# A change to a kernel

A Trainium2 kernel in raw Bass. Each change is traced through the code before it is run; then its result is given, and at the end why.

## The inputs

From the reference program:

~~~python
kernel_name = 'mk_gnn_ffn_d2_gnn_r8_1fa3ff'
~~~

The reference program's inputs, by name, type and shape:

~~~text
x: float32 [3750, 512]
src: int32 [60000]
dst: int32 [60000]
edge_type_8: int32 [60000]
edge_weight: float32 [60000]
L0_gnn_Wfc: float32 [8, 64, 512]
L0_gnn_Wa: float32 [8, 128]
L0_gnn_w1: float32 [256, 512]
L0_gnn_b1: float32 [256]
L0_gnn_w2: float32 [512, 256]
L0_gnn_b2: float32 [512]
L0_gnn_ln_g: float32 [512]
L0_gnn_ln_b: float32 [512]
L0_ffn_gate_weight: float32 [512, 16]
L0_ffn_w1: float32 [16, 512, 512]
L0_ffn_b1: float32 [16, 512]
L0_ffn_w2: float32 [16, 512, 512]
L0_ffn_b2: float32 [16, 512]
L1_gnn_W: float32 [512, 512]
L1_gnn_a_src: float32 [8, 64]
L1_gnn_a_dst: float32 [8, 64]
L1_gnn_et_emb: float32 [8, 8]
L1_gnn_ln_gamma: float32 [512]
L1_gnn_ln_beta: float32 [512]
L1_ffn_Wr: float32 [8, 512]
L1_ffn_br: float32 [8]
L1_ffn_W1: float32 [8, 512, 256]
L1_ffn_b1: float32 [8, 256]
L1_ffn_W2: float32 [8, 256, 512]
L1_ffn_b2: float32 [8, 512]
~~~

## The kernel

This version passes the check below. Parts that the changes do not touch are left out, as marked.

~~~python
from contextlib import ExitStack
import concourse.bass as bass
from concourse import mybir
F32 = mybir.dt.float32
BF16 = mybir.dt.bfloat16
I32 = mybir.dt.int32
ALU = mybir.AluOpType
ACT = mybir.ActivationFunctionType
AX = mybir.AxisListType.X
P = 128
N = 3750
D = 512
KC = D // P
NT = -(-N // P)
NPAD = NT * P
H, DH = 8, 64
E = 60000
CH = 16
GE = 256
J = GE // P
GC = 15
CL = GC * GE
EPAD = CH * CL
NG = EPAD // GE
NGR = -(-E // GE)
SB = 2 * GE
TBLK = 5
HD = D // 2
GS = GC - 2 * TBLK
SBT = 6
LEAD = 4
DR = 5
PICKS = CH * TBLK
PICKS_BEFORE = (3, 0)
TURNS_AT = ({**{22 + 3 * n: ("d", n) for n in range(GC - 1)}, 72: ("d", GC - 1), **{m: ("g", i) for i, m in enumerate((4, 9, 14, 38, 54))}},
            {**{4 + 4 * n: ("d", n) for n in range(GC - 1)}, 78: ("d", GC - 1), **{m: ("g", i) for i, m in enumerate((2, 7, 21, 37, 53))}})
OH = 4
HT = NT // 2
STEPS = NGR + NT - 1
HEAD = 6
MS = 4
# ... lines 42 to 48 stand in the diff
AHEAD = 3
PAD_DST = NPAD - 1
EPS = 1e-5
BIG = 1.0e30
TB = 3
NB = NT // TB
BT = TB * P
DFF0 = 256
E0 = 16
CAP = N // E0 * 2
Q0 = 4
# ... lines 60 to 63 left out
CB = 6
NEVER = 9999.0
assert TBLK * 2 + GS == GC and all(len(a) == GC + GS for a in TURNS_AT) and HT * H <= P and HT * 2 == NT
assert NT % TB == 0 and MT % TB == 0 and NT % CB == 0 and OS <= MS < HEAD and J == 2 and PQ * Q0 == CAP and NG >= NGR and P * CH * GC * J == EPAD
class Chain:
    def __init__(self, eng, sem):
        self.eng, self.sem, self.base, self.k, self.i, self.per = eng, sem, 0, 0, None, 0
# ... lines 71 to 82 left out
def wait_here(eng, sem, value, passed):
    eng.wait_ge(sem, value)
    eng.sem_inc(passed, 1)
def bcast_last(ap, n):
    return ap.unsqueeze(len(ap.shape)).to_broadcast([*ap.shape, n])
class Core:
    pass
def setup(k):
    nc = k.nc
    with ExitStack() as ctx:
        sem = lambda n: nc.alloc_semaphore(name="setup_" + n)
# ... lines 94 to 102 left out
        with nc.Block() as block:
            @block.gpsimd
            def _(pool):
                chain = Chain(pool, pool_chain)
                g = nc.gpsimd
                iota = lambda out, pattern, base=0, up=0: g.iota(out, pattern=pattern, base=base, channel_multiplier=up, allow_small_or_imprecise_dtypes=True)
                g.iota(gate_i[:, :], pattern=[[0, 1]], base=0, channel_multiplier=1)
                iota(k.steps[:, :], [[1, STEPS]])
                iota(k.node[:, :], [[P, NT]], up=1)
                iota(q7[:, :], [[0, CH], [1, H]])
                iota(spread_at[:, :], [[1, HT * H + P]], base=-HT * H)
                g.memset(one_i[:, :], 1)
                chain(g.iota(shifts[:, :], pattern=[[-1, 30]], base=29, channel_multiplier=0))
                pool.sem_inc(consts_ready, 1)
# ... lines 117 to 124 left out
            def _(dve):
# ... lines 126 to 128 left out
                v.memset(k.zero_bf[:, :], 0.0)
                dve.wait_ge(consts_ready, 1)
                v.tensor_single_scalar(pmod_i[:, 0:1], gate_i[:, :], H - 1, ALU.bitwise_and)
                chain(v.tensor_single_scalar(pmod_i[:, 1:2], gate_i[:, :], 3, ALU.logical_shift_right))
                v.tensor_copy(k.iota_bf[:, :], k.iota)
                v.tensor_copy(k.pid[:, :], gate_i[:, :])
                v.tensor_copy(k.lanes[:, 0:1], gate_i[:, :])
                v.tensor_scalar(k.lanes[:, 1:2], k.node[:, 0:1], float(P), None, ALU.add)
                v.tensor_tensor(k.bits[:, :], one_i[:, :], shifts[:, :], ALU.logical_shift_left)
                v.tensor_scalar(k.valid[:, :], k.node[:, :], float(N), None, ALU.is_lt)
                chain(v.tensor_copy(pmod[:, :], pmod_i[:, :]))
                v.tensor_scalar(k.spread[:, :], spread_at[:, :], pmod[:, 0:1], None, ALU.is_equal)
                v.tensor_copy(k.kind[:, :], pmod[:, 0:1])
                v.tensor_copy(k.half_tile[:, 0:1], pmod[:, 1:2])
                v.tensor_scalar(k.half_tile[:, 1:2], pmod[:, 1:2], float(HT), None, ALU.add)
                v.tensor_scalar(k.head_sel[:, :], k.iota[:, 0:H], pmod[:, 0:1], None, ALU.is_equal)
                v.tensor_scalar(k.head_sel_t[:, :], q7[0:H, :], k.pid[0:H, 0:1], None, ALU.is_equal)
                v.tensor_scalar(k.chunk_sel[:, 1:CH + 1], k.iota[:, 0:CH], pmod[:, 1:2], None, ALU.is_equal)
def normalise(k, out, t):
    return k.nc.vector.tensor_scalar(out, k.x[:, t, :], k.mv[:, t, 0:1], k.rstd[:, bass.ds(t, 1)], ALU.subtract, ALU.mult)
def front(k, name, layer, I, w_dram, a_src_dram, a_dst_dram):
    nc = k.nc
    slope = 0.01 if layer == 0 else 0.2
    with ExitStack() as ctx:
        sem = lambda n: nc.alloc_semaphore(name=name + n)
# ... lines 154 to 157 left out
        spread_out = k.alpha
        wide = sb("wide", [P, CL + 2], F32)
# ... lines 160 to 170 left out
        ck, cmp, freed, steps_f = (k.alpha[:, n * STEPS:(n + 1) * STEPS] for n in range(4))
        steps_i = k.alpha[:, 4 * STEPS:6 * STEPS].bitcast(I32).rearrange("p (a n) -> p a n", a=2)
        kt, kg, g256 = k.alpha[:, 6 * STEPS:6 * STEPS + NT], k.alpha[:, 6 * STEPS + NT:6 * STEPS + 2 * NT], k.alpha[:, 7 * STEPS:8 * STEPS]
        S = TBLK * SB
# ... lines 175 to 182 left out
        hn_t = lambda c, at: (k.alpha[:, at] if c == KC - 1 else edge[:, c, at])
# ... lines 184 to 235 left out
        with nc.Block() as block:
            @block.sync
            def _(sp):
                def load_x(b):
                    rows = I["x"] if layer == 0 else k.x_rows
                    last = NT // SBT - 1
                    full = SBT - 1 if layer == 0 and b == last else SBT
                    sp.dma_start(k.x[:, b * SBT:b * SBT + full, :],
                                 rows[b * SBT * P:(b * SBT + full) * P, :].rearrange("(t p) d -> p t d", p=P)).then_inc(x_loaded[b], 16)
                    if layer == 0 and b == last:
# ... lines 246 to 262 left out
                for c in range(CH):
                    rows = slice(c * H, (c + 1) * H)
                    if layer == 0:
                        sp.dma_start(wide[rows, :].bitcast(I32), I["dst_list"][c * CL:(c + 1) * CL + 2].partition_broadcast(H)).then_inc(wide_loaded, 16)
                    else:
                        sp.dma_start(wide[rows, 0:CL], I["weight_list"][c * CL:(c + 1) * CL].partition_broadcast(H)).then_inc(wide_loaded, 16)
# ... lines 269 to 305 left out
            def _(pool):
                def pick(i):
                    for j in range(J):
                        for c in range(CH):
# ... lines 310 to 313 left out
                            pool.indirect_dma_start(picked[:, at:at + H], None, k.src_scores[:, :],
                                                    bass.IndirectOffsetOnAxis(k.src_chunks[:, n:n + 1], 0)).then_inc(gathered[i * J + j], 16)
# ... lines 316 to 328 left out
                for n in range(NT):
                    if n % 8 == 4:
                        pool.wait_ge(scattered, 16 * n)
                    pool.indirect_dma_start(k.first_scores[:, :], bass.IndirectOffsetOnAxis(k.first_edge[:, n:n + 1], 0),
# ... lines 333 to 338 left out
            def _(dve):
# ... lines 340 to 385 left out
                dst = wide[:, :].bitcast(I32)
                def make_bounds(step):
                    if step == 0:
                        dve.wait_ge(wide_loaded, 16 * CH)
                        chain(v.tensor_tensor(bounds[:, PREV, :], dst[:, 0:CL], dst[:, 1:CL + 1], ALU.is_equal))
                    elif step == 1:
                        chain(v.tensor_tensor(bounds[:, NEXT, :], dst[:, 2:CL + 2], dst[:, 1:CL + 1], ALU.is_equal))
# ... lines 393 to 398 left out
                def count_ends(t):
                    chain(v.tensor_scalar(cmp[:, 0:NGR - 1], g256[:, 0:NGR - 1], incl[:, t:t + 1], 0.0, ALU.is_lt, ALU.add, accum_out=kt[:, t:t + 1]))
                def count_steps(t):
                    v.scalar_tensor_tensor(freed[0:1, 0:NGR], k.steps[0:1, 0:NGR], kg[0:1, t:t + 1], freed[0:1, 0:NGR], ALU.is_ge, ALU.add)
                    chain(v.scalar_tensor_tensor(ck, k.steps[:, :], kt[:, t:t + 1], ck, ALU.is_gt, ALU.add))
                if layer == 0:
# ... lines 405 to 407 left out
                    v.tensor_scalar(upper, src_i, float(HT * P), None, ALU.is_ge)
                    chain(v.tensor_single_scalar(part_i[:, 1, :], src_i, 7, ALU.logical_shift_right))
                    v.scalar_tensor_tensor(split[:, 0, :], upper, float(P), part_i[:, 0, :], ALU.mult, ALU.add)
                    chain(v.scalar_tensor_tensor(split[:, 1, :], upper, -float(HT), part_i[:, 1, :], ALU.mult, ALU.add))
                    dve.sem_inc(parts_ready, 1)
                    v.tensor_single_scalar(part_i[:, 0, :], dst_i, P - 1, ALU.bitwise_and)
                    chain(v.tensor_single_scalar(part_i[:, 1, :], dst_i, 7, ALU.logical_shift_right))
                    chain(v.tensor_copy(lo_hi, part_i))
                    lanes = k.ps[7][:, 0:P]
                    chain(v.tensor_copy(lanes, k.iota))
                    for b in range(NOH):
# ... lines 419 to 421 left out
                        v.tensor_tensor(oh_lo[:, b % 2], bcast_last(lo_hi[:, 0, at], P), lanes.unsqueeze(1).to_broadcast([P, TO, P]), ALU.is_equal)
                        v.tensor_tensor(oh_hi[:, b % 2], bcast_last(lo_hi[:, 1, at], NT), lanes[:, 0:NT].unsqueeze(1).to_broadcast([P, TO, NT]),
                                        ALU.is_equal).then_inc(onehots_made, 1)
                    dve.wait_ge(onehots_used, NOH)
                    chain(v.tensor_copy(hist, k.ps[5][:, 0:NT]))
                    dve.sem_inc(hist_ready, 1)
                    v.tensor_scalar(empty, hist, 0.0, None, ALU.is_equal)
                    v.tensor_scalar(dump, k.node[:, :], float(EPAD), None, ALU.add)
# ... lines 430 to 438 left out
                    dve.sem_inc(first_ready, 1)
                else:
                    dve.wait_ge(kinds_loaded, 16 * CH + 16)
                    v.tensor_tensor(by_kind[:, :, :], et[:, :].unsqueeze(1).to_broadcast([P, CH, H]), bcast_last(k.chunk_sel[:, 1:CH + 1], H), ALU.mult)
                    chain(v.tensor_scalar(e[:, :], e[:, :].bitcast(I32), k.kind[:, 0:1], None, ALU.is_equal))
                    dve.sem_inc(kinds_ready, 1)
                    dve.wait_ge(wide_loaded, 16 * CH)
                    for m in range(MP):
                        at = piece(m)
                        dve.wait_ge(kinds_spread, m + 1)
                        v.scalar_tensor_tensor(wide[:, at], k.ps[5 + m % 2][:, 0:at.stop - at.start], 1.0, wide[:, at], ALU.add, ALU.mult).then_inc(mod_read, 1)
# ... lines 450 to 452 left out
                if layer == 0:
                    v.memset(ck, 0.0)
                    v.tensor_scalar(freed, k.steps[:, :], 3.0, None, ALU.add)
                    chain(v.tensor_scalar(g256, k.steps[:, :], float(GE), float(GE), ALU.mult, ALU.add))
                for m in range(PICKS + 1):
# ... lines 458 to 466 left out
                    if m < PICKS:
# ... lines 468 to 472 left out
                        for half in range(2):
                            ins = v.tensor_scalar(onehot[:, m % OH, half, :], row_slots[c % 2][:, 0, b * SB:(b + 1) * SB], k.lanes[:, half:half + 1], None, ALU.is_equal)
                        ins.then_inc(onehot_ready, 1)
                    if m >= 1:
                        c, b, u = (m - 1) // TBLK, (m - 1) % TBLK, (m - 1) % 2
                        if b == 0:
                            dve.wait_ge(tiles_loaded[c % 2], c // 2 * 16 + 16)
                        if m >= 3:
                            dve.wait_ge(block_done, m - 2)
                        dve.wait_ge(selected, m)
                        v.scalar_tensor_tensor(masked[0:HT * H, u, :], row_slots[c % 2][0:HT * H, 1, b * SB:(b + 1) * SB], k.half_tile[0:HT * H, 0:1],
# ... lines 484 to 497 stand in the diff
                    pe.wait_ge(hn_ready, n + 1)
                    if n >= 2:
                        pe.wait_ge(hn_t_ready, n - 1)
                    for c in range(KC):
                        mm = nc.tensor.transpose(k.ps[n % 2][:, c * P:(c + 1) * P], hn[:, n % 2, c * P:(c + 1) * P], k.ident[:, :])
                    mm.then_inc(hn_turned, 1)
                def score(g):
                    tiles = group_tiles(g)
                    pe.wait_ge(hn_t_ready, tiles[-1] + 1)
                    if g >= 2:
                        pe.wait_ge(s_taken, g - 1)
# ... lines 509 to 577 left out
                for m in range(PICKS + 1):
                    if m < PICKS:
# ... lines 580 to 582 left out
                        for part in range(3):
                            for half in range(2):
                                mm = nc.tensor.matmul(k.ps[5 + m % 2][0:HT * H, :], parts[:, part, half, :], onehot[:, m % OH, half, :],
                                                      start=(part == 0 and half == 0), stop=(part == 2 and half == 1))
# ... lines 587 to 596 left out
            def _(act):
# ... lines 598 to 604 left out
                def take_scores(g):
# ... lines 606 to 611 left out
                    nc.scalar.copy(s_t[:, g % 2, 0:w_], k.ps[2 + g % 2][0:2 * H, 0:w_]).then_inc(s_taken, 1)
                root(0)
                root(1)
                for n in range(NT):
# ... lines 616 to 620 left out
                    nc.scalar.copy(edge[:, :, at], turned_x[:, 0:KC - 1, :])
                    nc.scalar.copy(k.alpha[:, at], turned_x[:, KC - 1, :]).then_inc(hn_t_ready, 1)
# ... lines 623 to 626 left out
                for n in range(NT):
# ... lines 628 to 632 left out
                    nc.scalar.copy(z[:, n % 2, :], k.ps[3 + n % 2][:, :]).then_inc(z_copied, 1)
# ... lines 634 to 638 left out
                for m, (kind, n) in enumerate(turn_order):
# ... lines 640 to 645 left out
                    nc.scalar.copy(out, k.ps[0][:, 0:GE]).then_inc(turn_copied, 1)
                    if kind == "d" and n + DR < GC:
                        load_dst(n + DR)
                for b in range(TBLK):
                    act.wait_ge(block_done, (CH - 1) * TBLK + b + 1)
                    nc.scalar.copy(e[:, b * SB:(b + 1) * SB], sums[b])
# ... lines 652 to 654 left out
        av = k.alpha[:, :].rearrange("p (c g j h) -> p c g j h", c=CH, g=GC, j=J)
        TURNS = GC * J
        TR = PT
        with nc.Block() as block:
# ... lines 659 to 662 left out
            def _(dve):
# ... lines 664 to 696 left out
                if layer == 1:
                    chain(v.tensor_tensor(e[:, :], e[:, :], wide[:, 0:CL], ALU.mult))
# ... lines 699 to 733 left out
def aggregate(k, name, layer):
    nc = k.nc
    with ExitStack() as ctx:
        sem = lambda n: nc.alloc_semaphore(name=name + n)
        sb = lambda n, s, d: ctx.enter_context(nc.sbuf_tensor(name + n, s, d))
        zg = sb("zg", [P, SLOTS, J, D], F32)
        msg = sb("msg", [P, MS, J * 2, HW], F32)
        onehot = sb("onehot", [P, OS - 1, J, P], F32)
        spare = [a[:, :, :].rearrange("p t h -> p (t h)")[:, 0:P] for a in (k.s_src, k.s_dst)]
        lanes_of = lambda m, j: onehot[:, m, j, :] if m < OS - 1 else spare[j]
        prepared, msg_ready, summed, evicted, cleared, chain_sem = (
# ... lines 745 to 761 stand in the diff
                    g = act.value_load(k.step_group[0:1, bass.ds(n, 1)], min_val=0, max_val=NGR - 1)
                    act.wait_ge(summed, n + (HEAD - MS + 1))
                    coef = k.alpha[:, bass.ds(g * (J * H), J * H)]
                    nc.scalar.copy(msg[:, n % MS, :, HD:HW], coef.rearrange("p (u h) -> p u h", u=J * 2))
                    nc.scalar.copy(scale[n % COEF], coef).then_inc(prepared, 1)
                act.sem_inc(evicted, 1)
                act.sem_inc(msg_ready, 2)
                act.wait_ge(cleared, 1)
                prepare(0)
                prepare(1)
                for n in range(STEPS):
                    evict(n)
# ... lines 774 to 780 stand in the diff
                for g in range(NGR):
                    r = g % SLOTS
                    if g >= SLOTS:
                        pool.wait_ge(slot_free, g - SLOTS + 1)
                    for j in range(J):
                        n = g * J + j
                        if n >= IN_FLIGHT:
                            f, i = divmod(n - IN_FLIGHT, J)
                            pool.wait_ge(gathered[f % SLOTS][i], (f // SLOTS + 1) * 16)
                        pool.indirect_dma_start(zg[:, r, j, :], None, k.z_rows[:, :],
                                                bass.IndirectOffsetOnAxis(k.src_groups[:, n:n + 1], 0)).then_inc(gathered[r][j], 16)
            @block.sync
            def _(sp):
                def free(n):
                    steps = sp.value_load(k.group_freed[0:1, n:n + 1], min_val=3, max_val=STEPS + 2)
                    sp.wait_ge(msg_ready, steps)
                    sp.sem_inc(slot_free, 1)
                for g in range(NGR):
                    for j in range(J):
                        sp.wait_ge(gathered[g % SLOTS][j], (g // SLOTS + 1) * 16)
                    sp.sem_inc(group_ready, 1)
                    if AHEAD <= g < AHEAD + NGR - SLOTS:
                        free(g - AHEAD)
# ... lines 804 to 810 stand in the diff
                    m = n % MS
                    g = dve.value_load(k.step_group[0:1, n:n + 1], min_val=0, max_val=NGR - 1)
                    dve.wait_ge(summed, n + 1 + HEAD - OS)
                    for j in range(J):
                        v.tensor_scalar(lanes_of(n % OS, j), lanes, k.step_base[:, n:n + 1],
                                        k.dst_groups[:, bass.ds(g * J + j, 1)], ALU.add, ALU.is_equal)
                    dve.wait_ge(prepared, n + 1)
                    dve.wait_ge(group_ready, g + 1)
                    z = zslots[:, bass.ds(g & (SLOTS - 1), 1), :].rearrange("p a (u h d) -> p (a u) h d", h=H // 2, d=DH)
                    v.tensor_tensor(msg[:, m, :, 0:HD].rearrange("p u (h d) -> p u h d", d=DH), z,
                                    bcast_last(scale[n % COEF].rearrange("p (u h) -> p u h", u=J * 2), DH), ALU.mult).then_inc(msg_ready, 1)
                chain = Chain(dve, chain_sem)
                dve.wait_ge(evicted, STEPS + 3)
                den = k.acc_all[:, 2:, HD:HW]
                inv = k.den_inv[:, :].rearrange("p (u h) -> p u h", h=H // 2)
                if layer == 0:
                    chain(v.tensor_scalar(inv, den, 1e-30, None, ALU.max))
                else:
                    chain(v.tensor_scalar(inv, den, 1e-10, None, ALU.add))
# ... lines 830 to 839 stand in the diff
                pe.sem_inc(summed, HEAD)
# ... lines 841 to 854 stand in the diff
    return a.rearrange("p t (a n) -> p (t a) n", a=2)
def tile_moments(k, chain, mv, stat, src):
    v = k.nc.vector
    for j in range(TB):
        ins = v.bn_stats(stat[:, j, :], src[:, j, :])
    chain(ins)
    for j in range(TB):
        ins = v.bn_aggr(mv[:, j, :], stat[:, j, :])
    return ins
def add_branch(k, dve, chain, n, res, mv, std, std_ready, gain, offset):
    v = k.nc.vector
# ... lines 866 to 885 left out
def renorm(k, act, n, xn, shift, x_ready, xn_ready):
    act.wait_ge(x_ready, n + 1)
    for j in range(TB):
        t = n * TB + j
        ins = k.nc.scalar.activation(xn[:, j, :], k.x[:, t, :], ACT.Identity, bias=shift[:, t:t + 1], scale=k.rstd[:, t:t + 1])
    ins.then_inc(xn_ready, 1)
def finish_layer0(k, I):
    nc = k.nc
    name = "fin0_"
    with ExitStack() as ctx:
        sem = lambda n: nc.alloc_semaphore(name=name + n)
# ... lines 897 to 907 left out
        room = k.alpha[:, :]
# ... lines 909 to 922 left out
        with nc.Block() as block:
# ... lines 924 to 940 left out
            def _(dve):
                v = nc.vector
                chain = Chain(dve, chain_sem)
                def divide(n):
                    a = node_sums(k, n * TB, TB).rearrange("p u (h d) -> p u h d", d=DH)
                    inv = k.den_inv[:, n * (TB * H):(n + 1) * (TB * H)].rearrange("p (u h) -> p u h", h=H // 2)
                    v.tensor_tensor(a, a, bcast_last(inv, DH), ALU.mult).then_inc(g_ready, 1)
# ... lines 948 to 953 left out
                def receive(n):
                    a = node_sums(k, n * TB, TB)
                    dve.wait_ge(y_turned, n * TB + TB)
                    chain(v.tensor_tensor(res.rearrange("p t (a n) -> p t a n", a=2), a.rearrange("p (t a) n -> p t a n", a=2),
                                          rowp[:, 0, :].rearrange("p (a n) -> p a n", a=2).unsqueeze(1).to_broadcast([P, TB, 2, HD]), ALU.add))
# ... lines 959 to 984 left out
            def _(act):
                chain = Chain(act, act_chain)
                def norm(n):
                    for j in range(TB):
                        t = n * TB + j
                        ins = nc.scalar.activation(hn[:, n % 2, j, :], k.x[:, t, :], ACT.Identity, bias=shift1[:, t:t + 1], scale=k.rstd[:, t:t + 1])
                    ins.then_inc(hn_ready, 1)
                def expo(n):
                    act.wait_ge(g_ready, n + 1)
                    chain(nc.scalar.activation(halves(ex[:, :, :]), node_sums(k, n * TB, TB), ACT.Relu, scale=-1.0))
                    nc.scalar.activation(ex[:, :, :], ex[:, :, :], ACT.Exp, scale=-1.0).then_inc(ex_ready, 1)
                def take(turned, n, out, at):
                    for j in range(TB):
                        act.wait_ge(turned, n * TB + (j + 1))
                        nc.scalar.copy(out[:, :, j * P:(j + 1) * P], k.ps[(at + j) % 2][:, :].rearrange("p (c n) -> p c n", c=KC)).then_inc(turn_copied, 1)
# ... lines 1000 to 1100 left out
def finish_layer1(k, I):
    nc = k.nc
    name = "fin1_"
    with ExitStack() as ctx:
        sem = lambda n: nc.alloc_semaphore(name=name + n)
# ... lines 1106 to 1110 left out
        x_t = k.alpha[:, 0:KC * BT].rearrange("p (c n) -> p c n", c=KC)
        zeros = k.alpha[:, KC * BT:KC * BT + D]
# ... lines 1113 to 1122 left out
        with nc.Block() as block:
# ... lines 1124 to 1139 left out
            def _(dve):
# ... lines 1141 to 1143 left out
                dve.sem_inc(shift_ready, 1)
                for n in range(NB):
                    a = node_sums(k, n * TB, TB)
                    heads = a.rearrange("p u (h d) -> p u h d", d=DH)
                    inv = k.den_inv[:, n * (TB * H):(n + 1) * (TB * H)].rearrange("p (u h) -> p u h", h=H // 2)
                    chain(v.tensor_tensor(heads, heads, bcast_last(inv, DH), ALU.mult))
# ... lines 1150 to 1162 left out
            def _(act):
                def norm(n):
                    for j in range(TB):
                        t = n * TB + j
                        ins = nc.scalar.activation(hn[:, n % 2, j, :], k.x[:, t, :], ACT.Identity, bias=shift[:, t:t + 1], scale=k.rstd[:, t:t + 1])
                    ins.then_inc(hn_ready, 1)
                def take(n):
                    if n > 0:
                        act.wait_ge(scored, n)
                    for j in range(TB):
                        act.wait_ge(x_turned, n * TB + (j + 1))
                        nc.scalar.copy(x_t[:, :, j * P:(j + 1) * P], k.ps[j][:, :].rearrange("p (c n) -> p c n", c=KC)).then_inc(turn_copied, 1)
# ... lines 1175 to 1210 left out
def choose_tokens(k, I):
    nc = k.nc
    name = "choose_"
    with ExitStack() as ctx:
        sem = lambda n: nc.alloc_semaphore(name=name + n)
# ... lines 1216 to 1238 left out
        with nc.Block() as block:
# ... lines 1240 to 1248 left out
            def _(dve):
# ... lines 1250 to 1254 left out
                v.tensor_tensor(logits[:, :, :], logits[:, :, :], bcast_last(red[:, :], E0), ALU.subtract).then_inc(to_act, 1)
# ... lines 1256 to 1262 left out
                chain(v.tensor_tensor(by_expert, logits[:, :, :], bcast_last(red[:, :], E0), ALU.mult))
                chain(v.tensor_tensor(by_expert, by_expert, bcast_last(k.valid[:, :], E0), ALU.mult))
                chain(v.tensor_tensor(by_expert, by_expert, bcast_last(vm1[:, :], E0), ALU.add))
# ... lines 1266 to 1270 left out
                with dve.Fori(0, 15) as b:
                    chain.enter(b, per)
                    bits = step_bits[:, bass.ds(b, 1), :].rearrange("p a d -> p (a d)")
                    low = step_bits[:, bass.ds(b, 1), 0:1].rearrange("p a d -> p (a d)").to_broadcast([P, E0])
                    chain(v.tensor_tensor(cand[:, :, :], thr[:, :].unsqueeze(1).to_broadcast([P, 3, E0]), bcast_last(bits, E0), ALU.bitwise_or))
                    chain(v.tensor_tensor(at_least[:, :, :, :], aff[:, :, :].unsqueeze(1).to_broadcast([P, 3, E0, NT]),
                                          bcast_last(cand[:, :, :].bitcast(F32), NT), ALU.is_ge))
                    chain(v.tensor_reduce(count[:, :, :], at_least[:, :, :, :], AX, ALU.add))
                    dve.sem_inc(to_pe, 1)
                    dve.wait_ge(from_pe, b + 1)
                    chain(v.tensor_scalar(flag[:, :, :], k.ps[0][:, 0:3 * E0].rearrange("p (d e) -> p d e", d=3), float(CAP), None, ALU.is_ge))
# ... lines 1282 to 1285 left out
                level = bcast_last(thr[:, :].bitcast(F32), NT)
                v.tensor_tensor(sel[:, 0, :, :], aff[:, :, :], level, ALU.is_gt)
                chain(v.tensor_tensor(sel[:, 1, :, :], aff[:, :, :], level, ALU.is_equal))
                dve.sem_inc(to_pe, 1)
# ... lines 1290 to 1300 left out
                chain(v.tensor_tensor(incl[:, 1], incl[:, 1], bcast_last(count[:, 0, :], NT), ALU.add))
# ... lines 1302 to 1313 left out
                chain(v.tensor_scalar(tmp_q, pos[:, :, :], float(PQ), None, ALU.is_ge))
                for q in range(2, Q0):
                    chain(v.scalar_tensor_tensor(tmp_q, pos[:, :, :], float(q * PQ), tmp_q, ALU.is_ge, ALU.add))
                v.tensor_tensor(in_quarter[:, :, :, :].rearrange("p e t q -> p (e t) q"), bcast_last(flat(tmp_q), Q0),
                                k.iota[:, 0:Q0].unsqueeze(1).to_broadcast([P, W, Q0]), ALU.is_equal)
                chain(v.scalar_tensor_tensor(place[:, :, :], tmp_q, -float(PQ), pos[:, :, :], ALU.mult, ALU.add))
                v.tensor_tensor(by_quarter[:, :, :, :, :].rearrange("p e t q f -> p (e t) q f"),
                                bcast_last(in_quarter[:, :, :, :].rearrange("p e t q -> p (e t) q"), 5),
# ... lines 1322 to 1337 left out
def experts0(k, I):
# ... lines 1339 to 1342 left out
    with ExitStack() as ctx:
        sem = lambda n: nc.alloc_semaphore(name=name + n)
# ... lines 1345 to 1357 left out
            sem(n) for n in ("chain", "turned", "xg_t_ready", "h_ready", "h_done", "y_ready", "y_done"))
# ... lines 1359 to 1365 left out
        b1_col = lambda e, f: b1[:, :, :].rearrange("p e f -> p (e f)")[:, bass.ds(e * F + f, 1)]
        gate_col = lambda e, q: k.slot_gate[:, :, :].rearrange("p e q -> p (e q)")[:, bass.ds(e * Q0 + q, 1)]
        tokens = k.slot_token[:, :, :].rearrange("p e q -> p (e q)")
        gates = k.slot_gate[:, :, :].rearrange("p e q -> p (e q)")
        with nc.Block() as block:
# ... lines 1371 to 1381 left out
            def _(pool):
                def gather(n, u):
                    wait_here(pool, gather_tok_ready, n + 1, passed)
                    for q in range(Q0):
                        pool.indirect_dma_start(xg[:, u, q, :], None, k.hn_rows[:, :],
                                                bass.IndirectOffsetOnAxis(gather_tok[:, u, q:q + 1], 0)).then_inc(gathered[u], 16)
                def body(i, last):
                    for u in range(U):
                        if not last:
# ... lines 1391 to 1393 left out
                        for q in range(Q0):
                            pool.indirect_dma_start(k.x_rows[:, :], bass.IndirectOffsetOnAxis(add_tok[:, u, q:q + 1], 0),
                                                    y[:, u, q, :], None, compute_op=ALU.add).then_inc(added, 16)
                        pool.wait_ge(added, i * (U * Q0 * 16) + (u + 1) * Q0 * 16)
                        pool.sem_inc(added_all, 1)
# ... lines 1399 to 1404 left out
            def _(dve):
                v = nc.vector
                chain = Chain(dve, chain_sem)
                def place_list(n, b):
                    at = k.place[:, :, :].rearrange("p e t -> p (e t)")[:, bass.ds(n * NT, NT)]
                    v.tensor_tensor(placed[:, b], bcast_last(at, PQ), k.iota_bf[:, 0:PQ].unsqueeze(1).to_broadcast([P, NT, PQ]),
                                    ALU.is_equal).then_inc(placed_ready, 1)
                def read_list(n, b):
                    dve.wait_ge(list_copied, n + 1)
                    at = bass.ds(n * Q0, Q0)
                    v.tensor_tensor(part[:, 1, :], listed[:, b, :, 4], listed[:, b, :, 3], ALU.add)
                    chain(v.scalar_tensor_tensor(part[:, 0, :], listed[:, b, :, 1], float(P), listed[:, b, :, 0], ALU.mult, ALU.add))
                    v.tensor_tensor(gates[:, at], part[:, 1, :], listed[:, b, :, 2], ALU.add)
                    chain(v.tensor_copy(tokens[:, at], part[:, 0, :]))
                def body(i, lists, last):
                    for u in range(U):
# ... lines 1421 to 1425 left out
                        v.tensor_copy(add_tok[:, u, :], tokens[:, bass.ds(e * Q0, Q0)]).then_inc(add_tok_ready, 1)
                        dve.wait_ge(w_loaded[u], i * 48 + 48)
                        for q in range(Q0):
                            dve.wait_ge(y_ready, i * (U * Q0) + (u * Q0 + q + 1))
                            if q == 0 and not last:
                                v.tensor_copy(gather_tok[:, u, :], tokens[:, bass.ds(e * Q0 + U * Q0, Q0)]).then_inc(gather_tok_ready, 1)
# ... lines 1432 to 1435 left out
                dve.sem_inc(added_all, U)
                dve.sem_inc(y_done, U * Q0)
# ... lines 1438 to 1453 left out
            def _(act):
                def take(n):
                    for q in range(Q0):
                        act.wait_ge(turned, n * Q0 + (q + 1))
                        nc.scalar.copy(xg_t[:, :, q * PQ:(q + 1) * PQ],
                                       k.ps[q][:, 0:KC * PQ].rearrange("p (c n) -> p c n", c=KC)).then_inc(xg_t_ready, 1)
                def take_list(n, bank, b):
                    act.wait_ge(list_summed, n + 1)
                    nc.scalar.copy(listed[:, b, :, :].rearrange("p q f -> p (q f)"), k.ps[bank][0:PQ, 0:Q0 * 5]).then_inc(list_copied, 1)
                def body(i, lists, last):
                    for u in range(U):
# ... lines 1465 to 1467 left out
                        if not (last and u == U - 1):
# ... lines 1469 to 1480 left out
            def _(pe):
# ... lines 1482 to 1491 left out
                def sum_list(n, bank, b):
                    pe.wait_ge(placed_ready, n + 1)
                    for t in range(NT):
                        mm = nc.tensor.matmul(k.ps[bank][0:PQ, 0:Q0 * 5], placed[:, b, t, :],
                                              k.by_quarter[:, bass.ds(n, 1), t, :, :].rearrange("p a q f -> p (a q f)"),
                                              start=(t == 0), stop=(t == NT - 1))
                    mm.then_inc(list_summed, 1)
                def body(i, lists, last):
                    for u in range(U):
                        pe.wait_ge(w_loaded[u], i * 48 + 48)
                        pe.wait_ge(xg_t_ready, i * (U * Q0) + (u * Q0 + Q0))
                        if not last:
# ... lines 1504 to 1508 left out
                        if not (last and u == U - 1):
# ... lines 1510 to 1537 left out
def route1(k, I):
    nc = k.nc
    name = "route1_"
    with ExitStack() as ctx:
        sem = lambda n: nc.alloc_semaphore(name=name + n)
# ... lines 1543 to 1550 left out
        both = sb("both", [P, E1, NT], F32)
# ... lines 1552 to 1576 left out
        with nc.Block() as block:
# ... lines 1578 to 1586 left out
            def _(pool):
                g = nc.gpsimd
                g.iota(tile_at[:, :], pattern=[[P, MT]], base=0, channel_multiplier=0, allow_small_or_imprecise_dtypes=True)
                g.iota(dump[:, :], pattern=[[P, 2]], base=MT * P, channel_multiplier=1, allow_small_or_imprecise_dtypes=True).then_inc(consts, 1)
            @block.vector
            def _(dve):
# ... lines 1593 to 1600 left out
                v.tensor_tensor(lg[:, :, :], lg[:, :, :], bcast_last(red[:, :], E1), ALU.subtract).then_inc(to_act, 1)
# ... lines 1602 to 1604 left out
                chain(v.tensor_tensor(lg[:, :, :], lg[:, :, :], bcast_last(red[:, :], E1), ALU.mult))
# ... lines 1606 to 1616 left out
                v.tensor_tensor(k.weights[:, :, :], top[:, :, 0:2], bcast_last(red[:, :], 2), ALU.mult)
                expert = k.iota[:, 0:E1].unsqueeze(1).to_broadcast([P, NT, E1])
                for s in range(2):
                    ins = v.tensor_tensor(oh[:, s, :, :], expert, bcast_last(top_f[:, s, :], E1), ALU.is_equal)
                chain(ins)
                for s in range(2):
                    ins = v.tensor_tensor(oh[:, s, :, :], oh[:, s, :, :], bcast_last(k.valid[:, :], E1), ALU.mult)
# ... lines 1624 to 1657 left out
                dve.sem_inc(named_ready, 1)
                for b in range(PIECES):
# ... lines 1660 to 1662 left out
                    v.tensor_tensor(low[:, b % LOWS, :, :], bcast_last(slot_bf[:, 0, at], P), k.iota_bf[:, :].unsqueeze(1).to_broadcast([P, WB, P]),
                                    ALU.is_equal).then_inc(low_ready, 1)
# ... lines 1665 to 1689 left out
def experts1(k, I):
    nc = k.nc
    name = "exp1_"
    with ExitStack() as ctx:
        sem = lambda n: nc.alloc_semaphore(name=name + n)
# ... lines 1695 to 1705 left out
        R = MT // TB
        with nc.Block() as block:
            @block.sync
            def _(sp):
                rows = k.slot_out[0:MT * P].rearrange("(t p) d -> t p d", p=P)
                sp.sem_inc(y_free, TB)
                with sp.Fori(0, R) as i:
# ... lines 1713 to 1716 left out
                    sp.sem_inc(y_free, TB)
            @block.gpsimd
            def _(pool):
                for n in range(MT):
                    if n >= TB:
                        pool.wait_ge(turned, n + 1)
                    pool.indirect_dma_start(xin[:, n % TB, :], None, k.hn_rows[:, :],
                                            bass.IndirectOffsetOnAxis(k.slot_tokens[:, n:n + 1], 0)).then_inc(x_loaded[n % TB], 16)
# ... lines 1725 to 1760 left out
            def _(pe):
# ... lines 1762 to 1790 left out
                pe.sem_inc(y_done, TB)
                pe.sem_inc(x_t_ready, TB)
                pe.sem_inc(g_ready, TB)
                pe.sem_inc(turned, TB)
# ... lines 1795 to 1807 left out
def combine1(k, out):
    nc = k.nc
    name = "combine_"
    with ExitStack() as ctx:
        sem = lambda n: nc.alloc_semaphore(name=name + n)
# ... lines 1813 to 1816 left out
        chain_sem = sem("chain")
        gathered = [sem(f"gathered{j}") for j in range(CB)]
        R = NT // CB
        with nc.Block() as block:
# ... lines 1821 to 1836 left out
            def _(pool):
                with pool.Fori(0, R) as i:
                    for j in range(CB):
                        wait_here(pool, idx_ready, i * CB + (j + 1), passed)
                        for s in range(2):
                            pool.indirect_dma_start(yg[:, j, s, :], None, k.slot_out[:, :],
                                                    bass.IndirectOffsetOnAxis(idx[:, j, s:s + 1], 0)).then_inc(gathered[j], 16)
            @block.sync
            def _(sp):
                with sp.Fori(0, R - 1) as i:
                    sp.wait_ge(x_done, i * CB + CB)
                    sp.dma_start(out[0:(R - 1) * CB * P, :].rearrange("(i j p) d -> i p j d", j=CB, p=P)[i],
                                 k.x[:, bass.ds(i * CB, CB), :]).then_inc(stored, 16)
                sp.wait_ge(x_done, NT)
                last = (R - 1) * CB
                sp.dma_start(out[last * P:(NT - 1) * P, :].rearrange("(j p) d -> p j d", p=P), k.x[:, last:NT - 1, :]).then_inc(stored, 16)
                sp.dma_start(out[(NT - 1) * P:N, :], k.x[0:N - (NT - 1) * P, NT - 1, :]).then_inc(stored, 16)
                sp.wait_ge(stored, 16 * (R + 1))
def build(nc, I, out):
    k = Core()
    k.nc = nc
    with ExitStack() as ctx:
        sb = lambda n, s, d: ctx.enter_context(nc.sbuf_tensor(n, s, d))
        k.banks = ctx.enter_context(nc.psum_tensor("bank", [P, 8, 512], F32))
        k.ps = [k.banks[:, b, :] for b in range(8)]
# ... lines 1862 to 1874 left out
        k.before = sb("before", [P, P], F32)
        k.steps = sb("steps", [P, STEPS], F32)
        k.iota = k.steps[:, 0:P]
# ... lines 1878 to 1882 left out
        k.lanes = sb("lanes", [P, 2], F32)
# ... lines 1884 to 1892 left out
        k.step_group = sb("step_group", [1, STEPS + 2], I32)
        k.step_tile = sb("step_tile", [1, LATE + STEPS], I32)
        k.group_freed = sb("group_freed", [1, NGR], I32)
        k.zero_bf = sb("zero_bf", [P, P], BF16)
        k.step_base = sb("step_base", [P, STEPS], F32)
# ... lines 1898 to 1914 left out
        for layer in range(2):
            w, a_src, a_dst = (("L0_gnn_WfcT", "L0_gnn_a_src", "L0_gnn_a_dst"), ("L1_gnn_WT", "L1_gnn_a_src", "L1_gnn_a_dst"))[layer]
            with ExitStack() as gnn:
                k.alpha = gnn.enter_context(nc.sbuf_tensor(f"alpha{layer}", [P, NG * J * H], F32))
                stage(front, f"front{layer}_", layer, I, I[w], I[a_src], I[a_dst])
                k.acc_all = gnn.enter_context(nc.sbuf_tensor(f"acc{layer}", [P, (NT + 1) * 2, HW], F32))
# ... lines 1921 to 1959 left out
    I = {n: nc.dram_tensor("in_" + n, v.shape, mb.dt.from_np(v.dtype), kind="ExternalInput").ap() for n, v in arrays.items()}
# ... lines 1961 to 1964 left out
~~~

## The check

Each version is built for the chip and then run in the instruction-level simulator with its race detector on. The run must end, and the outputs must be finite and agree with the reference within bounds. A version can fail by a data race, a semaphore race, a deadlock, NaN or inf, wrong values, a read of memory that it has not written, or a refusal by the build. The simulator fills memory that was never written with NaN and refuses most reads of bytes that still belong to an earlier tile. The race detector takes semaphore waits and drains, with what follows from them, as order. Queue order serves between TensorE's matmuls and transposes, except in the row-tile case below; on another engine it does not order a compute instruction's write after an earlier compute instruction's read, whatever the distance. It also counts as data races, when nothing orders them, two engines on one PSUM bank and 32-partition quadrant, reads included; two matmuls from different row tiles of one tiling mode into one bank and quadrant; and two Pool instructions in which different Q7 cores both read or both write the same 16 partitions, the cores being counted from each operand's start partition. A wait on an engine's compute instruction covers its earlier compute instructions. Most reads of SBUF or PSUM bytes last written under another tensor's name are refused, padding included.

## Change 1, to the kernel above

~~~diff
--- before.py
+++ after.py
@@ -42,7 +42,7 @@
 OS = 3
 COEF = 3
 SLOTS = 8
-IN_FLIGHT = 2
+IN_FLIGHT = 3
 LATE = 1
 HD = D // 2
 HW = HD + H // 2
@@ -484,14 +484,22 @@
                                                k.ps[5 + u][0:HT * H, :], ALU.is_equal, ALU.mult).then_inc(mask_done, 1)
                 if layer == 0:
                     v.tensor_copy(steps_i[:, 1, :], ck)
-                    v.tensor_scalar(k.step_base[:, :], ck, float(P), None, ALU.mult)
+                    chain(v.tensor_scalar(k.step_base[:, :], ck, float(P), None, ALU.mult))
+                    tile, third, last = steps_i[0:1, 1, :], steps_i[0:1, 0, :], steps_f[0:1, :]
+                    packed = k.step_tile[:, LATE:]
+                    v.tensor_scalar(packed, tile, 512.0, 272.0, ALU.mult, ALU.add)
+                    chain(v.tensor_scalar(third, tile, 43.0, None, ALU.mult))
+                    chain(v.tensor_single_scalar(third, third, 7, ALU.logical_shift_right))
+                    chain(v.scalar_tensor_tensor(third, third, -3.0, tile, ALU.mult, ALU.add))
+                    v.tensor_scalar(last, third, 2.0, None, ALU.is_equal)
+                    chain(v.scalar_tensor_tensor(packed, third, -238.0, packed, ALU.mult, ALU.add))
+                    chain(v.scalar_tensor_tensor(packed, last, 336.0, packed, ALU.mult, ALU.add))
                     chain(v.tensor_tensor(steps_f, k.steps[:, :], ck, ALU.subtract))
                     chain(v.tensor_copy(steps_i[:, 0, :], steps_f))
-                    v.memset(k.step_tile[:, 0:LATE], 0)
+                    v.memset(k.step_tile[:, 0:LATE], 272)
                     v.memset(k.step_group[:, STEPS:], 0)
                     v.tensor_copy(k.group_freed[:, :], freed[0:1, 0:NGR])
-                    v.tensor_copy(k.step_group[:, 0:STEPS], steps_i[0:1, 0, :])
-                    chain(v.tensor_copy(k.step_tile[:, LATE:], steps_i[0:1, 1, :]))
+                    chain(v.tensor_copy(k.step_group[:, 0:STEPS], steps_i[0:1, 0, :]))
             @block.tensor
             def _(pe):
                 def turn(n):
@@ -745,17 +753,17 @@
             sem("prepared"), sem("msg_ready"), sem("summed"), sem("evicted"), sem("cleared"), sem("chain"))
         group_ready, slot_free = sem("group_ready"), sem("slot_free")
         gathered = [[sem(f"gathered{r}_{j}") for j in range(J)] for r in range(SLOTS)]
-        lanes = k.ps[4][:, 0:P]
-        scale = [k.ps[5 + u][:, 0:J * H] for u in range(COEF)]
+        lanes = k.ps[6][:, 0:P]
+        scale = [k.ps[7][:, u * P:u * P + J * H] for u in range(COEF)]
         zslots = zg[:, :, :, :].rearrange("p r j d -> p r (j d)")
         with nc.Block() as block:
             @block.scalar
             def _(act):
                 def evict(n):
                     act.wait_ge(evicted, n + 1)
-                    t = act.value_load(k.step_tile[0:1, bass.ds(n, 1)], min_val=0, max_val=NT - 1)
+                    x = act.value_load(k.step_tile[0:1, n:n + 1], min_val=0, max_val=(NT - 1) * 512 + 272)
                     act.wait_ge(summed, n + (HEAD - 1))
-                    nc.scalar.copy(k.acc_all[:, bass.ds(t * 2, 2), :], k.banks[:, bass.ds(((t + 1) & 1) * 2, 2), 0:HW]).then_inc(evicted, 1)
+                    nc.scalar.copy(k.acc_all[:, bass.ds((x >> 9) * 2, 2), :], k.banks[:, bass.ds((x >> 6) & 6, 2), 0:HW]).then_inc(evicted, 1)
                 def prepare(n):
                     if n >= COEF:
                         act.wait_ge(msg_ready, n)
@@ -774,7 +782,7 @@
                     prepare(n + 2)
                 evict(STEPS)
                 act.wait_ge(summed, STEPS + HEAD)
-                nc.scalar.copy(k.acc_all[:, NT * 2:, :], k.banks[:, (NT - 1) % 2 * 2:(NT - 1) % 2 * 2 + 2, 0:HW]).then_inc(evicted, 1)
+                nc.scalar.copy(k.acc_all[:, NT * 2:, :], k.banks[:, (NT - 1) % 3 * 2:(NT - 1) % 3 * 2 + 2, 0:HW]).then_inc(evicted, 1)
                 act.wait_ge(evicted, STEPS + 3)
             @block.gpsimd
             def _(pool):
@@ -804,7 +812,7 @@
             @block.vector
             def _(dve):
                 v = nc.vector
-                v.memset(k.banks[:, 0:4, :], 0.0)
+                v.memset(k.banks[:, 0:6, :], 0.0)
                 v.tensor_copy(lanes, k.iota[:, :]).then_inc(cleared, 1)
                 dve.wait_ge(cleared, 1)
                 for n in range(STEPS):
@@ -830,10 +838,10 @@
                 chain(v.reciprocal(k.den_inv[:, :], k.den_inv[:, :]))
             @block.tensor
             def _(pe):
-                bank = lambda t, half: bass.ds((t & 1) * 2 + half, 1)
-                def open_tile(t):
+                bank = lambda b, half: bass.ds(b + half, 1)
+                def open_tile(b):
                     for half in range(2):
-                        mm = nc.tensor.matmul(k.banks[:, bank(t, half), 510:512].rearrange("p a n -> p (a n)"), k.zero_bf[:, :], k.zero_bf[:, 0:2],
+                        mm = nc.tensor.matmul(k.banks[:, bank(b, half), 510:512].rearrange("p a n -> p (a n)"), k.zero_bf[:, :], k.zero_bf[:, 0:2],
                                               start=True, stop=True, skip_group_check=True)
                     return mm
                 pe.wait_ge(cleared, 1)
@@ -841,14 +849,14 @@
                 open_tile(0)
                 for n in range(STEPS):
                     m = n % MS
-                    t = pe.value_load(k.step_tile[0:1, n + LATE:n + LATE + 1], min_val=0, max_val=NT - 1)
+                    x = pe.value_load(k.step_tile[0:1, n + LATE:n + LATE + 1], min_val=0, max_val=(NT - 1) * 512 + 272)
                     pe.wait_ge(msg_ready, n + 3)
                     for j in range(J):
                         for half in range(2):
-                            nc.tensor.matmul(k.banks[:, bank(t, half), 0:HW].rearrange("p a n -> p (a n)"), lanes_of(n % OS, j), msg[:, m, j * 2 + half, :],
+                            nc.tensor.matmul(k.banks[:, bank(x & 6, half), 0:HW].rearrange("p a n -> p (a n)"), lanes_of(n % OS, j), msg[:, m, j * 2 + half, :],
                                              start=False, stop=True, skip_group_check=True)
-                    pe.wait_ge(evicted, n + 3)
-                    open_tile(t + 1).then_inc(summed, 1)
+                    pe.wait_ge(evicted, n + 2)
+                    open_tile((x >> 3) & 6).then_inc(summed, 1)
 def node_sums(k, t, n):
     return k.acc_all[:, t * 2 + 2:(t + n) * 2 + 2, 0:HD]
 def halves(a):
~~~

### Trace

1. Hunks.
- `IN_FLIGHT` 2 to 3: Pool waits on `gathered[r][j]`.
- `front`, layer 0: `step_tile` now holds a packed word; scratch `steps_i[0:1,0,:]`, `steps_f[0:1,:]`; memset value 272.
- `lanes` moves from bank 4 to 6; `scale` moves from banks 5, 6, 7 to columns 0, 128, 256 of bank 7.
- `evict`: row `(x >> 9) * 2`, banks `(x >> 6) & 6`.
- Final evict: `% 3`.
- DVE memset covers banks 0 to 5.
- `bank`, `open_tile` take a bank number.
- PE: banks `x & 6`, opens `(x >> 3) & 6`, waits `evicted >= n + 2` instead of `n + 3`.

2. Packing. Is the decode right? `third` is (43t >> 7), then t − 3·that. For t=2: 86>>7=0, r=2. For t=3: 129>>7=1, r=0. For t=29: 1247>>7=9, r=2. The word is 512t + 272 − 238r + 336·[r=2].
- r=0: low part 272 = 256+16; `x&6`=0, (272>>3)&6 = 34&6 = 2, (272>>6)&6 = 4.
- r=1: 34; `x&6`=2, (34>>3)&6=4, evict pair 0.
- r=2: 272−476+336=132; `x&6`=4, 16&6=0, 2&6=2.
The current pair is 2r, the opened pair belongs to t+1, the evicted pair to t−1. 512t adds 64t after `>>3` and 8t after `>>6`, both invisible to `&6`. The largest word is 29·512+132=14980, under `max_val` 15120 and exact in fp32. The final evict uses 29%3·2=4, banks 4 and 5, matching r=2. The seed 272 decodes as t=0: banks 4, 5 into rows 0, 1, which the memset 0:6 has now written; DVE's `cleared` increment follows it.

3. Ordering in the packing code. The first `chain` covers the copy into `tile`. The unchained write of `packed` is covered by the next `chain` before `packed` is reread. The unchained write of `last` is covered by the following chain on the −238 line. `last` and `third` are overwritten by `steps_f` and `steps_i[:,0,:]` only after chained readers. All SBUF inputs start at partition 0. Scratch is written under `k.alpha` before each read. The body of `Chain.__call__` is left out; it is taken as increment-and-wait from its use.

4. `IN_FLIGHT`=3. At n=3 Pool waits `gathered[0][0] >= 16`; at n=19 it waits on f=8, `gathered[0][0] >= 32`. That gather was issued at n=16, after `slot_free >= 1`. Each semaphore has one DMA outstanding, since reuse at n+16 follows the wait at n+3. Every wait names an earlier-issued DMA, so no cycle forms.

5. Counters. `summed` starts at 6 and PE step s raises it to 7+s. `msg_ready` starts at 2 and DVE step s raises it to 3+s. `evicted` starts at 1 and evict(m) raises it to m+2. prepare(p) raises `prepared` to p+1. ACT order: prepare(0), prepare(1), then evict(n), prepare(n+2).

6. Accumulator rotation. evict(m) uses the word of step m−1 and waits `summed >= m+5`, so PE step m−2 is done. It reads the pair of t(m−1)−1, whose last write is at step m−2 or earlier. Is the relaxed PE wait enough? `evicted >= n+2` means evict(n) is done before step n opens pair t(n)+1. While evict(m) runs, PE can at most be in the matmuls of step m, into t(m−1) or t(m−1)+1, or in the open at step m−1 of t(m−1)+1. Modulo 3 these differ from t(m−1)−1, provided t rises by at most one per step. The open at step m could hit pair t(m−1)+2, the same pair, but it waits on evict(m). Pair t(n)+1 last held t(n)−2; evict(n) has read it if t just advanced, and an earlier evict has otherwise. The Trainium skill, page "PSUM — Partial Sum Buffer", says a first matmul clears written-bits rather than data, so repeated evicts of t−1 still see its sums. The rotation holds.

7. `lanes` in bank 6. Within `aggregate` DVE writes it, waits `cleared`, and alone reads it. PE and ACT stay in banks 0 to 5 and 7. Nothing shares bank 6.

8. `scale` in bank 7. Can ACT and DVE touch the bank together? ACT writes with `nc.scalar.copy(scale[n % COEF], coef).then_inc(prepared, 1)`; DVE reads `scale[n % COEF]` in the `tensor_tensor` that increments `msg_ready`. Both span 128 partitions.
- prepare(0) and prepare(1) wait on `summed >= 3` and `>= 4`, met by the initial 6, and skip the `msg_ready` wait because n < `COEF`.
- DVE step 0 waits `summed >= 4`, `prepared >= 1`, `group_ready >= g+1`. `prepared >= 1` covers prepare(0) only. `group_ready` comes from SP and the gathers, with no link to ACT's prepare(1).
- prepare(1) writes bank 7 columns 128 to 143; DVE step 0 reads columns 0 to 15. Neither waits on the other.
- prepare(2), columns 256 to 271, waits `summed >= 5` and evict(0)'s `summed >= 5`, both already met, so it is also unordered with DVE step 0.
- Middle trip: prepare(p) waits `msg_ready >= p` (DVE step p−3) and `summed >= p+3` (PE step p−4); the preceding evict(p−2) waits the same PE step. For p=100, DVE steps 98 and 99 remain unordered with the write.
- One line between `evict(n)` and `prepare(n + 2)` may be hidden by the hunk boundary; prepare(0) and prepare(1) are printed back to back, so the first pair does not depend on it.
The old layout gave each slot its own bank, so the per-slot waits sufficed. The same PSUM page states that two engines in one bank and quadrant collide even at disjoint columns, and the check counts this as a data race.

9. Ranking. The new operands are legal engine and memory pairs: four-byte writes, one PSUM input per DVE instruction. Whether the builder accepts the register shifts and the wider `bass.ds` bounds rests on its own code, which the Trainium skill does not say; the decoded values stay in range. Decode, rotation and gather waits close. The bank 7 sharing has no ordering on any schedule and arises at the first step of layer 0's `aggregate`. The forecast is a data race between ACT's write of `scale[1]` and DVE's read of `scale[0]`.

Verdict before the run: it fails with a data race (chance of passing: 5 in 100).

### Result

The version failed with a data race.

~~~text
PsumBankConflict: PSUM bank conflict (core 0): Activation WRITE(bank) and the earlier DVE READ(bank) both use PSUM bank 7, partitions 0-31, and nothing orders them: the earlier instruction is DVE instruction #627 and engine Activation is only synchronized with DVE instructions through #624.
Prior Instruction I-23122 : DVE TensorTensor out=[dt.float32@aggregate0_msg_set:[[4160, 128], [260, 4], [1, 256]]] in=[dt.float32@aggregate0_zg_set:R[DVE_tmp_23129][[8192, 128], [1, 1024]], dt.float32@bank_set+3584:[[4096, 128], [1, 16], [0, 64]]] op=AluOpType.mult  update:S[aggregate0_msg_ready]++1
Current Instruction I-4280 : ACT TensorCopy out=[dt.float32@bank_set+3712:[[4096, 128], [1, 16]]] in=[dt.float32@alpha0_set:R[Activation_tmp_4278][[3840, 128], [1, 16]]]  update:S[aggregate0_prepared]++1
~~~

## Trying a fix

Step 8 found it: elements 3584 and 3712 are bank 7's `scale[0]`, read by DVE #627, and `scale[1]`, written by ACT, synchronized only through #624. The `scale` line set it off. This fix gives each live slot its own bank; only 6 and 7 remain, so `lanes` must leave PSUM.

~~~diff
--- before.py
+++ after.py
@@ -41,5 +41,5 @@
 MS = 4
 OS = 3
-COEF = 3
+COEF = 2
 SLOTS = 8
 IN_FLIGHT = 3
@@ -754,6 +754,6 @@
         group_ready, slot_free = sem("group_ready"), sem("slot_free")
         gathered = [[sem(f"gathered{r}_{j}") for j in range(J)] for r in range(SLOTS)]
-        lanes = k.ps[6][:, 0:P]
-        scale = [k.ps[7][:, u * P:u * P + J * H] for u in range(COEF)]
+        lanes = k.iota[:, :]
+        scale = [k.ps[6 + u][:, 0:J * H] for u in range(COEF)]
         zslots = zg[:, :, :, :].rearrange("p r j d -> p r (j d)")
         with nc.Block() as block:
@@ -767,5 +767,5 @@
                 def prepare(n):
                     if n >= COEF:
-                        act.wait_ge(msg_ready, n)
+                        act.wait_ge(msg_ready, n + 1)
                     g = act.value_load(k.step_group[0:1, bass.ds(n, 1)], min_val=0, max_val=NGR - 1)
                     act.wait_ge(summed, n + (HEAD - MS + 1))
@@ -813,6 +813,5 @@
             def _(dve):
                 v = nc.vector
-                v.memset(k.banks[:, 0:6, :], 0.0)
-                v.tensor_copy(lanes, k.iota[:, :]).then_inc(cleared, 1)
+                v.memset(k.banks[:, 0:6, :], 0.0).then_inc(cleared, 1)
                 dve.wait_ge(cleared, 1)
                 for n in range(STEPS):
~~~

`prepare(n)` now waits for DVE step n-2, the last reader of its bank, while step n-1 reads the other one. `lanes` takes the same values from SBUF. No cycle forms: DVE step n needs only `prepare(n)` and PE step n-3, and the last `prepare(STEPS + 1)` waits for `STEPS + 2`, which `msg_ready` reaches. The rotation and the packed words follow the trace; a fault hidden later in them is the remaining risk. Chance of passing: 86 in 100.

The patched version passed the check.

The simulator run confirms that one bank per live slot with `msg_ready >= n + 1` closes the fault; the patched version was not run on a chip. It cures, and it keeps the packing, the three pairs and `IN_FLIGHT = 3`, untested singly. It gives up the third slot, so `prepare(n)` waits for DVE step n-2 instead of n-3, and `lanes` in PSUM. "DVE step n needs only" omits `dve.wait_ge(group_ready, g + 1)`. "`lanes` must leave PSUM" is too strong: `COEF = 1`, with its waits rewritten to match, would leave bank 6 to it.

## Why change 1 failed

The rule comes from the Trainium skill, page "PSUM — Partial Sum Buffer": two engines must be ordered per bank and 32-partition quadrant, even at disjoint columns. Before the change `k.ps[5 + u]` gave each slot its own bank, so `prepared >= n + 1` and `msg_ready >= n` ordered every same-bank pair. By that page a chip is harmed too when the accesses overlap: status 1004, and the reader mostly gets wrong data (not run).

The trace in hindsight. Step 8 decided it, with the right cause.

One remark in step 8 is false: "One line … may be hidden by the hunk boundary". The hunk begins directly after the printed `evict(n)`, so zero lines are hidden.

Step 3 rested on the left-out `Chain.__call__`. Step 6 rested on "t rises by at most one per step", which depends partly on left-out lines. Its reason for the repeated evicts, that a first matmul clears bits and not data, is not what keeps the sums: with three pairs the open at step n goes to t(n)+1 and never to the pair of t(n)−1.

The patched version keeps the packing, the rotation and `IN_FLIGHT = 3`, which settles steps 2, 3, 4 and 6 for the simulator only. Step 7's `lanes` in bank 6 is no longer there to be tested. Step 9's doubt about the register shifts is settled: the build accepted them. The trace named no second fault, and the passing run showed none.

To carry over. When a change packs PSUM ring slots that had a bank each into one bank, and two engines access them, recheck the waits per bank and quadrant: per-slot waits can leave one engine's access to a slot unordered against the other's access to a neighbouring slot.
